# A change to a kernel

A Trainium2 kernel in raw Bass. Each change is traced through the code before it is run; then its result is given, and at the end why.

## The inputs

From the reference program:

~~~python
kernel_name = 'mk_xattn_ffn_d2_seqx_r4_7e9017'
~~~

The reference program's inputs, by name, type and shape:

~~~text
x: float32 [16, 512, 256]
ctx_1024: float32 [16, 64, 256]
mask_Bx1xSxS2_fk0: float32 [16, 1, 512, 64]
mask_Bx1xSxS2_ik1: int32 [16, 1, 512, 64]
L0_xattn_Wq: float32 [256, 256]
L0_xattn_bq: float32 [256]
L0_xattn_Wk: float32 [256, 256]
L0_xattn_bk: float32 [256]
L0_xattn_Wv: float32 [256, 256]
L0_xattn_bv: float32 [256]
L0_xattn_Wo: float32 [256, 256]
L0_xattn_bo: float32 [256]
L0_ffn_w_gate: float32 [768, 256]
L0_ffn_w_up: float32 [768, 256]
L0_ffn_w_down: float32 [256, 768]
L1_xattn_Wo: float32 [256, 256]
L1_xattn_bo: float32 [256]
L1_ffn_gate_w: float32 [16, 256]
L1_ffn_e_bias: float32 [16]
L1_ffn_gate_proj: float32 [16, 128, 256]
L1_ffn_up_proj: float32 [16, 128, 256]
L1_ffn_down_proj: float32 [16, 256, 128]
L1_ffn_shared_gate_w: float32 [128, 256]
L1_ffn_shared_up_w: float32 [128, 256]
L1_ffn_shared_down_w: float32 [256, 128]
~~~

## The kernel

This version passes the check below. Parts that the changes do not touch are left out, as marked.

~~~python
from contextlib import ExitStack
import concourse.bass as bass
from concourse import mybir
P = 128
F32, F16, BF16 = mybir.dt.float32, mybir.dt.float16, mybir.dt.bfloat16
I32, I16, U16 = mybir.dt.int32, mybir.dt.int16, mybir.dt.uint16
ALU, ACT, AX = mybir.AluOpType, mybir.ActivationFunctionType, mybir.AxisListType
RMAX = bass.bass_isa.ReduceOp.max
B, S, D = 16, 512, 256
KEYS, HEADS, HD = 64, 16, 16
NT = B * S // P
TPB = S // P
KC = D // P
HPP = P // HD
PAIRS = HEADS // 2
VC = HD + 1
# ... lines 17 to 19 left out
NE, INTER = 16, 128
GROUPS, PER_GROUP, TOPK_GROUP, TOP_K, SCALING = 4, 4, 2, 4, 2.5
WS = 64.0
QMAX = 32767.0
EPS = 1e-5
PASSES = ((0, 0), (0, 1), (1, 0))
def bc(ap, axis, n):
    a = ap.unsqueeze(axis)
    shape = list(a.shape)
    shape[axis] = n
    return a.to_broadcast(shape)
class Tiles:
    def __init__(self, count, unroll, lead, depth):
        self.count, self.unroll, self.lead, self.depth = count, unroll, lead, depth
    def run(self, eng, step):
        for n in range(self.lead):
            step(n // self.unroll, n % self.unroll, lambda lag, n=n: 0 <= n - lag < self.count)
        with eng.Fori(self.lead // self.unroll, self.count // self.unroll) as r:
            for j in range(self.unroll):
                step(r, j, lambda lag: True)
        for n in range(self.count, self.count + self.depth):
            step(n // self.unroll, n % self.unroll, lambda lag, n=n: 0 <= n - lag < self.count)
def since(value, least=1):
    return not isinstance(value, int) or value >= least
def wait(eng, sem, value):
    if since(value):
        eng.wait_ge(sem, value)
class Chain:
    def __init__(self, eng, sem):
        self.eng, self.sem, self.n = eng, sem, 0
# ... lines 50 to 53 left out
class Stage:
    cleared = []
    def __init__(self, nc, name):
        self.nc, self.name, self.ctx, self.sems = nc, name, ExitStack(), []
# ... lines 58 to 61 left out
        for sem in self.sems:
            self.nc.gpsimd.sem_clear(sem)
        for sem in Stage.cleared:
# ... lines 65 to 67 left out
    def sb(self, name, shape, dt):
        return self.ctx.enter_context(self.nc.sbuf_tensor(f"{self.name}_{name}", shape, dt))
    def sem(self, name):
        self.sems.append(self.nc.alloc_semaphore(f"{self.name}_{name}"))
        return self.sems[-1]
def constants(nc, g):
    with Stage(nc, "const") as st:
        zeroed = st.sem("zeroed")
        written = st.sem("written")
        with nc.Block() as block:
            @block.gpsimd
            def _(pool):
# ... lines 80 to 82 left out
                nc.gpsimd.affine_select(out=g.ident32[:, :], in_=g.ident32[:, :], compare_op=ALU.not_equal,
                                        fill=1.0, base=0, pattern=[[-1, P]], channel_multiplier=1).then_inc(written, 1)
                nc.gpsimd.affine_select(out=g.head_mask[:, :, :], in_=g.head_mask[:, :, :], compare_op=ALU.is_ge,
                                        fill=0.0, base=0, pattern=[[-HD, HPP], [0, KEYS]],
                                        channel_multiplier=1).then_inc(written, 1)
                pool.wait_ge(written, 2)
                nc.gpsimd.affine_select(out=g.head_mask[:, :, :], in_=g.head_mask[:, :, :], compare_op=ALU.is_ge,
                                        fill=0.0, base=HD - 1, pattern=[[HD, HPP], [0, KEYS]],
# ... lines 91 to 96 left out
def finish_stats(nc, eng, g, side, sems):
    steps, var_ready, std_ready, done = sems
    if side == "act":
        eng.wait_ge(var_ready, 1)
        nc.scalar.activation(g.rstd[:, :], g.var[:, :], ACT.Sqrt).then_inc(std_ready, 1)
        return
    chain = Chain(eng, steps)
    even_m, even_v = g.stats[:, :, 1], g.stats[:, :, 2]
    odd_m, odd_v = g.stats[:, :, 4], g.stats[:, :, 5]
    chain(nc.vector.tensor_tensor(g.mean[:, :], even_m, odd_m, ALU.add))
    chain(nc.vector.tensor_scalar(g.mean[:, :], g.mean[:, :], 0.5, None, ALU.mult))
    chain(nc.vector.tensor_tensor(g.var[:, :], even_m, odd_m, ALU.subtract))
    chain(nc.vector.tensor_tensor(g.var[:, :], g.var[:, :], g.var[:, :], ALU.mult))
    chain(nc.vector.tensor_scalar(g.var[:, :], g.var[:, :], 0.25, EPS, ALU.mult, ALU.add))
    chain(nc.vector.tensor_tensor(g.rstd[:, :], even_v, odd_v, ALU.add))
# ... lines 112 to 118 stand in the diff
        ctx_parts = st.sb("ctx_parts", [P, 2, KC, B * KEYS], F16)
        w_raw = st.sb("w_raw", [P, 4, KC, D], F32)
        loaded = {k: st.sem(f"loaded_{k}") for k in ("ctx", "w", "bias", "ctx_dup")}
        x_loaded = [st.sem(f"x_loaded{b}") for b in range(B if layer == 0 else 0)]
        split_hi, split_lo = st.sem("split_hi"), st.sem("split_lo")
        zeroed, ones_set = st.sem("zeroed"), st.sem("ones_set")
# ... lines 125 to 135 stand in the diff
            targets = [wq, wo, wkv[:, 0], wkv[:, 1]]
        else:
            ctx_dup = st.sb("ctx_dup", [P, B, D], F32)
            k_parts = ctx_parts
            names = ["L1_xattn_WoT"]
            targets = [wo]
        NW = len(names)
        with nc.Block() as block:
            @block.sync
            def _(sp):
# ... lines 146 to 155 stand in the diff
                        sp.dma_start(v_bias[KEYS * e:KEYS * (e + 1)],
                                     bv[e:e + 1].to_broadcast([KEYS, PAIRS, HD])).then_inc(loaded["bias"], 16)
                    for b in range(B):
                        sp.dma_start(g.res[:, TPB * b:TPB * (b + 1), :],
                                     io["x"][b].rearrange("(t p) d -> p t d", p=P)).then_inc(x_loaded[b], 16)
                else:
# ... lines 162 to 170 stand in the diff
                    col = e * VC + HD
                    nc.gpsimd.memset(vbd[KEYS * e:KEYS * (e + 1), :, :, col:col + 1], 1.0).then_inc(ones_set, 1)
            @block.scalar
            def _(act):
                act.wait_ge(loaded["ctx"], 16)
                nc.scalar.copy(ctx_parts[:, 0], ctx_t[:, :, :]).then_inc(split_hi, 1)
                for n in range(NW):
                    act.wait_ge(loaded["w"], 16 * NW)
                    nc.scalar.mul(targets[n][:, 0], w_raw[:, n], WS).then_inc(split_hi, 1)
                if layer == 0:
                    for h in range(KC):
# ... lines 182 to 188 stand in the diff
            @block.tensor
            def _(pe):
                if layer:
# ... lines 192 to 201 left out
                for b in range(B):
                    if b >= 4:
                        pe.wait_ge(v_stored, 2 * (b - 3))
                    for e in range(2):
                        for k in range(KC):
                            w = [wkv[:, 1, i, k, :].rearrange("c (p e d) -> c e p d", e=2, d=HD)[:, e] for i in range(2)]
                            for i, (a, m) in enumerate(PASSES):
                                last = nc.tensor.matmul(ps[KEYS * e:KEYS * (e + 1), 4 + b % 4, 0:PAIRS * HD],
                                                        ctx_parts[:, a, k, KEYS * b:KEYS * (b + 1)], w[m],
                                                        start=(k == 0 and i == 0), stop=(k == KC - 1 and i == 2))
# ... lines 212 to 217 stand in the diff
                    dve.wait_ge(split_hi, n + 2)
# ... lines 219 to 225 stand in the diff
                        raw = w_raw[:, n, :, :].rearrange("p k n -> p (k n)")
                        nc.vector.tensor_scalar(raw, ps[:, n], 1.0 / WS, key_bias[:, h:h + 1], ALU.mult, ALU.add).then_inc(k_lo, 1)
                        dve.wait_ge(k_lo, 2 * n + 1)
                        nc.vector.tensor_tensor(k_parts[:, 1, h, 512 * c:512 * (c + 1)], raw,
                                                k_parts[:, 0, h, 512 * c:512 * (c + 1)], ALU.subtract).then_inc(k_lo, 1)
# ... lines 231 to 238 left out
                if layer == 0:
                    for b in range(B):
                        dve.wait_ge(v_product, b + 1)
                        for e in range(2):
                            rows = slice(KEYS * e, KEYS * (e + 1))
                            nc.vector.scalar_tensor_tensor(
                                vbd[rows, b, :, VC * e:VC * e + HD],
                                ps[rows, 4 + b % 4, 0:PAIRS * HD].rearrange("p (a d) -> p a d", d=HD), 1.0 / WS,
                                v_bias[rows], ALU.mult, ALU.add).then_inc(v_stored, 1)
# ... lines 248 to 253 left out
                else:
                    dve.wait_ge(loaded["ctx_dup"], 32)
                    for e in range(2):
                        rows = slice(KEYS * e, KEYS * (e + 1))
                        nc.vector.tensor_copy(vbd[rows, :, :, VC * e:VC * e + HD],
# ... lines 259 to 267 stand in the diff
        probs = st.sb("probs", [P, 4, HEADS, KEYS], F32)
        probs_t = st.sb("probs_t", [P, 2, PAIRS, P], F32)
        row_max = st.sb("row_max", [P, 4, HEADS], F32)
        row_sum = st.sb("row_sum", [P, 2, HEADS], F32)
        heads_out = st.sb("heads_out", [P, 2, D], F32)
# ... lines 273 to 279 stand in the diff
            mask = st.sb("mask", [P, TPB, KEYS], I32)
# ... lines 281 to 289 stand in the diff
        ps_s = ps[:, 1:3, :].rearrange("p a (h k) -> p (a h) k", k=KEYS)
# ... lines 291 to 343 stand in the diff
                                    last = nc.tensor.matmul(ps_q[:, m], wq[:, a, k, P * m:P * (m + 1)],
# ... lines 345 to 368 stand in the diff
                                                        start=(layer == 0 and i == 0), stop=(i == 2))
                        last.then_inc(s["scores"], 1)
# ... lines 371 to 489 stand in the diff
                        nc.vector.reciprocal(row_sum[:, slot], ps_v[:, :, HD]).then_inc(s["recip"], 1)
                        dve.wait_ge(s["recip"], u + 1)
# ... lines 492 to 501 stand in the diff
(M_H, M_G, M_U, M_V, M_O, S_H, INV_H, K_G, S_G, K_U, K_V, K_O, K_OUT, TMP, S_U, S_V) = range(16)
def col(g, c):
    return g.scal[:, c:c + 1]
# ... lines 505 to 510 left out
def ffn_prep(nc, g, io, w_gu, w_d, h_parts_t, scratch):
    NB = NI * D // QB
    WCOLS = NI * D
    with Stage(nc, "quant") as st:
        raw = scratch[:, 0:6 * WCOLS].bitcast(F32).rearrange("p (t n) -> p t n", t=3)
        ratio = scratch[:, 6 * WCOLS:8 * WCOLS].bitcast(F32)
        w_parts = scratch[:, 8 * WCOLS:10 * WCOLS].bitcast(F16).rearrange("p (a n) -> p a n", a=2)
        block_max = st.sb("block_max", [P, NB], F32)
# ... lines 519 to 531 stand in the diff
        with nc.Block() as block:
            @block.sync
            def _(sp):
                for n, name in enumerate(("w_gate", "w_up")):
                    sp.dma_start(raw[:, n].rearrange("p (i d) -> p i d", d=D),
                                 io[f"L0_ffn_{name}"].rearrange("(i p) d -> p i d", p=P)).then_inc(s["raw_loaded"], 16)
                sp.dma_start(raw[:, 2].rearrange("p (r i) -> p r i", r=KC),
                             io["L0_ffn_w_down"].rearrange("(r p) i -> p r i", p=P)).then_inc(s["raw_loaded"], 16)
                sp.wait_ge(s["raw_loaded"], 48)
            @block.gpsimd
            def _(pool):
                pool.wait_ge(s["row_peak"], 1)
                nc.gpsimd.partition_all_reduce(col(g, M_H), row_peak[:, :], P, RMAX).then_inc(s["all_peak"], 1)
# ... lines 545 to 556 stand in the diff
                    src = ps16[4 + n % 4][:, 0:FF]
                    part, q = (n % 4) // 2, n % 2
# ... lines 559 to 562 left out
                    nc.scalar.copy(dst, src).then_inc(s["w_stored"], 1)
                def step(r, j, live):
                    if live(0):
                        c = 2 * r + j
                        act.wait_ge(s["h_int"], c + 1)
                        wait(act, s["h_t"], c - 1)
                        nc.scalar.copy(h_split[:, j, 0], h_int[:, j]).then_inc(s["h_hi"], 1)
# ... lines 570 to 578 left out
            def _(pe):
# ... lines 580 to 592 left out
                def step(r, j, live):
                    if live(1):
                        c, slot = 2 * r + j - 1, (j - 1) % 2
                        pe.wait_ge(s["h_lo"], c + 1)
# ... lines 597 to 603 left out
                        last.then_inc(s["h_t"], 1)
                pipe.run(pe, step)
            @block.vector
            def _(dve):
# ... lines 608 to 615 stand in the diff
                    chain(nc.vector.tensor_reduce(block_max[:, :], blocks, AX.X, ALU.max, apply_absolute_value=True))
                    chain(nc.vector.tensor_scalar(block_step[:, :], block_max[:, :], 1.0 / 7.0, 1e-12, ALU.mult, ALU.max))
                    chain(nc.vector.reciprocal(block_inv[:, :], block_step[:, :]))
# ... lines 619 to 622 left out
                    if t:
                        dve.wait_ge(s["w_t"], 4 * t)
                    chain(nc.vector.tensor_scalar(w_parts[:, 0], ratio, WS, None, ALU.mult))
                    nc.vector.scalar_tensor_tensor(w_parts[:, 1], ratio, WS, w_parts[:, 0], ALU.mult,
                                                   ALU.subtract).then_inc(s["w_split"], 1)
# ... lines 628 to 644 left out
                        nc.vector.tensor_tensor(h_split[:, j, 1], h_int[:, j], h_split[:, j, 0], ALU.subtract).then_inc(s["h_lo"], 1)
# ... lines 646 to 653 left out
def ffn_peaks(nc, g, w_gu, h_parts_t):
    pipe = Tiles(NC, 1, 1, 0)
# ... lines 656 to 692 left out
def ffn_gate(nc, g, w_gu, h_parts_t, gate_int):
    pipe = Tiles(NC, 1, 1, 0)
# ... lines 695 to 720 left out
                        act.sem_inc(s["held"], 1)
# ... lines 722 to 753 left out
def ffn_up(nc, g, io, w_gu, h_parts_t, gate_int):
    pipe = Tiles(NC, 1, 1, 0)
    with Stage(nc, "up") as st:
# ... lines 757 to 761 left out
        stored = [st.sem(f"up_stored{n}") for n in range(PAIR_I)]
        s = {k: st.sem(k) for k in ("product", "up_int", "sig", "sig_int", "gate_int", "value", "peak", "row_peak",
                                    "all_peak", "steps")}
        with nc.Block() as block:
# ... lines 766 to 783 left out
            def _(act):
                def step(r, j, live):
                    for n in range(PAIR_I):
                        u = PAIR_I * r + n
                        wait(act, s["peak"], u - PAIR_I + 1)
                        nc.scalar.activation(sig[:, n], gate_int(n)[:, :, bass.ds(r * S, S)], ACT.Sigmoid,
                                             scale=col(g, S_G)).then_inc(s["sig"], 1)
# ... lines 791 to 793 left out
                        nc.scalar.activation(up_int[:, n], g.psum[:, 2 * n:2 * n + 2, :], ACT.Identity,
                                             scale=col(g, K_U)).then_inc(s["up_int"], 1)
# ... lines 796 to 827 left out
def ffn_down(nc, g, io, w_d, gate_int, res):
    pipe = Tiles(NC, 2, 2, 0)
    with Stage(nc, "down") as st:
        up_int = st.sb("up_int", [P, PAIR_I, 2, S], I16)
        o_int = st.sb("o_int", [P, PAIR_I, 2, S], I16)
        o_parts = st.sb("o_parts", [P, PAIR_I, 2, 2, S], F16)
# ... lines 834 to 877 left out
                    nc.vector.tensor_tensor(o_parts[:, n, 1], o_int[:, n], o_parts[:, n, 0], ALU.subtract).then_inc(s["o_lo"], 1)
# ... lines 879 to 904 left out
def moe_prep(nc, g, io, res, h_t):
    HT, LO = range(1, 3)
    NX = NE * NT
    pipe = Tiles(NT, 4, 8, LO)
    with Stage(nc, "route") as st:
        normed = st.sb("normed", [P, 4, D], F32)
# ... lines 911 to 913 left out
        scores = st.sb("scores", [P, NT, NE], F32)
# ... lines 915 to 923 left out
        sems = (st.sem("stat_steps"), st.sem("var_ready"), st.sem("std_ready"), st.sem("rstd_ready"))
        s = {k: st.sem(k) for k in ("loaded", "gate_hi", "gate_lo", "normed", "h_t", "h_hi", "h_lo", "logits",
                                    "logits_out", "scores", "steps")}
# ... lines 927 to 1032 left out
def moe(nc, g, io, res, h_t):
    WN = 2 * KC * INTER + D
    HALF = 2
    with Stage(nc, "moe") as st:
# ... lines 1037 to 1041 left out
        raw_loaded = [st.sem(f"raw_loaded{n}") for n in range(2)]
# ... lines 1043 to 1161 left out
def build(nc, io, upto=99):
    Stage.cleared = []
    with ExitStack() as ctx:
        def sb(name, shape, dt):
            return ctx.enter_context(nc.sbuf_tensor(name, shape, dt))
        g = Shared()
        g.psum = ctx.enter_context(nc.psum_tensor("psum", [P, 8, 512], F32))
        g.ident32 = sb("ident32", [P, P], F32)
        g.ident16 = sb("ident16", [P, P], F16)
        g.identb = sb("identb", [P, P], BF16)
        g.head_mask = sb("head_mask", [P, HPP, KEYS], F16)
        g.stats = sb("stats", [P, NT, 6], F32)
# ... lines 1174 to 1180 stand in the diff
        g.scal = sb("scal", [P, 16], F32)
        g.res = sb("res", [P, NT, D], F32)
        wide = sb("wide", [P, NT * 2 * KC * P], F16)
        constants(nc, g)
        wide_rows = wide[:, :].bitcast(F32).rearrange("p (t d) -> p t d", d=D)
        res_words = g.res[:, :, :].rearrange("p t d -> p (t d)")
        shape = dict(a=2, b=B, m=KC, h=HPP)
        def attend(layer, res, kbd):
            with nc.sbuf_tensor(f"values{layer}", [P, B, PAIRS, 2 * VC], F32) as vbd:
# ... lines 1190 to 1193 left out
        with Stage(nc, "ffn") as st:
# ... lines 1195 to 1199 left out
            with nc.sbuf_tensor("w_gu", [P, 2, 2, KC, FF], F16) as w_gu:
# ... lines 1201 to 1210 left out
        with nc.sbuf_tensor("expert_w", [P, NE + 1, NT], F32) as g.expert_w:
            h_t = res_words.bitcast(F16).rearrange("p (a k n) -> p a k n", a=2, k=KC)
            moe_prep(nc, g, io, wide_rows, h_t)
            moe(nc, g, io, wide_rows, h_t)
def dump(nc, io, rows):
    with nc.semaphore("dumped") as sem, nc.Block() as block:
# ... lines 1217 to 1242 left out
def program(nc, arrays, upto=99):
    io = {k: nc.dram_tensor(k, v.shape, mybir.dt.from_np(v.dtype), kind="ExternalInput").ap() for k, v in arrays.items()}
    io["x1_spill"] = nc.dram_tensor("x1_spill", (P, B, TPB, D), F32, kind="Internal").ap()
    io["up_spill"] = nc.dram_tensor("up_spill", (P, NC, PAIR_I, 2, S), I16, kind="Internal").ap()
    if upto != 99:
        io["dbg"] = nc.dram_tensor("dbg", (P, NT, D), F32, kind="ExternalOutput").ap()
    io["out"] = nc.dram_tensor("out", (B, S, D), F32, kind="ExternalOutput").ap()
# ... lines 1250 to 1256 left out
    return run(nc, [arrays], core_ids=[0]).results[0]["out"]
~~~

## The check

Each version is built for the chip and then run in the instruction-level simulator with its race detector on. The run must end, and the outputs must be finite and agree with the reference within bounds. A version can fail by a data race, a semaphore race, a deadlock, NaN or inf, wrong values, a read of memory that it has not written, or a refusal by the build. The simulator fills memory that was never written with NaN and refuses most reads of bytes that still belong to an earlier tile.

## Change 1, to the kernel above

~~~diff
--- before.py
+++ after.py
@@ -112,7 +112,8 @@
     chain(nc.vector.tensor_scalar(g.rstd[:, :], g.rstd[:, :], 1.0 / D, None, ALU.mult))
     nc.vector.tensor_tensor(g.var[:, :], g.var[:, :], g.rstd[:, :], ALU.add).then_inc(var_ready, 1)
     eng.wait_ge(std_ready, 1)
-    nc.vector.reciprocal(g.rstd[:, :], g.rstd[:, :]).then_inc(done, 1)
+    chain(nc.vector.reciprocal(g.rstd[:, :], g.rstd[:, :]))
+    nc.vector.scalar_tensor_tensor(g.shift[:, :], g.mean[:, :], -1.0, g.rstd[:, :], ALU.mult, ALU.mult).then_inc(done, 1)
 def attention_prep(nc, g, io, layer, kbd, vbd, wq, wo):
     with Stage(nc, f"prep{layer}") as st:
         ctx_t = st.sb("ctx_t", [P, KC, B * KEYS], F32)
@@ -125,11 +126,16 @@
         k_product, k_hi, k_lo = st.sem("k_product"), st.sem("k_hi"), st.sem("k_lo")
         v_product, v_stored = st.sem("v_product"), st.sem("v_stored")
         stats_done = st.sem("stats_done")
+        out_bias = st.sb("out_bias", [1, D], F32)
+        bias_low = st.sb("bias_low", [1, D], F16)
+        bias_loaded, bias_zeroed, bias_hi = st.sem("bias_loaded"), st.sem("bias_zeroed"), st.sem("bias_hi")
+        bias_lo, bias_placed = st.sem("bias_lo"), st.sem("bias_placed")
         sems = (st.sem("stat_steps"), st.sem("var_ready"), st.sem("std_ready"), st.sem("rstd_ready"))
         ps = g.psum
         if layer == 0:
             wkv = st.sb("wkv", [P, 2, 2, KC, D], F16)
             v_bias = st.sb("v_bias", [P, PAIRS, HD], F32)
+            q_bias_raw = st.sb("q_bias_raw", [P, KC], F32)
             key_bias = st.sb("key_bias", [P, KC], F32)
             k_parts = st.sb("k_parts", [P, 2, KC, B * KEYS], F16)
             names = ["L0_xattn_Wq", "L0_xattn_Wo", "L0_xattn_Wk", "L0_xattn_Wv"]
@@ -146,10 +152,11 @@
                 sp.dma_start(ctx_t[:, :, :], io["ctx_T"].rearrange("(k p) n -> p k n", p=P)).then_inc(loaded["ctx"], 16)
                 for n, name in enumerate(names):
                     sp.dma_start(w_raw[:, n], io[name].rearrange("(k p) n -> p k n", p=P)).then_inc(loaded["w"], 16)
-                bo = io[f"L{layer}_xattn_bo"].rearrange("(a n) -> a n", a=1)
-                sp.dma_start(g.out_bias[:, :], bo.to_broadcast([P, D])).then_inc(loaded["bias"], 16)
+                sp.dma_start(out_bias[:, :], io[f"L{layer}_xattn_bo"].rearrange("(a n) -> a n", a=1)).then_inc(bias_loaded, 16)
+                sp.wait_ge(bias_lo, 1)
+                sp.dma_start(g.bias_rows[1:2, :], bias_low[:, :]).then_inc(bias_placed, 16)
                 if layer == 0:
-                    sp.dma_start(g.q_bias[:, :], io["L0_xattn_bq"].rearrange("(k p) -> p k", p=P), allow_slow_non_contiguous=True).then_inc(loaded["bias"], 16)
+                    sp.dma_start(q_bias_raw[:, :], io["L0_xattn_bq"].rearrange("(k p) -> p k", p=P), allow_slow_non_contiguous=True).then_inc(loaded["bias"], 16)
                     sp.dma_start(key_bias[:, :], io["L0_xattn_bk"].rearrange("(k p) -> p k", p=P), allow_slow_non_contiguous=True).then_inc(loaded["bias"], 16)
                     bv = io["L0_xattn_bv"].rearrange("(p e d) -> e p d", e=2, d=HD)
                     for e in range(2):
@@ -162,9 +169,11 @@
                     for e in range(2):
                         sp.dma_start(ctx_dup[KEYS * e:KEYS * (e + 1)],
                                      io["ctx"].rearrange("b k d -> k b d")).then_inc(loaded["ctx_dup"], 16)
-                sp.wait_ge(loaded["bias"], 16 * (5 if layer == 0 else 1))
+                sp.wait_ge(bias_placed, 16)
             @block.gpsimd
             def _(pool):
+                nc.gpsimd.memset(g.ones_rows[:, :], 1.0)
+                nc.gpsimd.memset(g.bias_rows[:, :], 0.0).then_inc(bias_zeroed, 1)
                 nc.gpsimd.memset(vbd[:, :, :, :], 0.0).then_inc(zeroed, 1)
                 pool.wait_ge(zeroed, 1)
                 for e in range(2):
@@ -182,7 +191,7 @@
                         for c in range(2):
                             n = 2 * h + c
                             act.wait_ge(k_product, n + 1)
-                            act.wait_ge(loaded["bias"], 16 * 5)
+                            act.wait_ge(loaded["bias"], 16 * 4)
                             nc.scalar.activation(k_parts[:, 0, h, 512 * c:512 * (c + 1)], ps[:, n], ACT.Identity,
                                                  bias=key_bias[:, h:h + 1], scale=1.0 / WS).then_inc(k_hi, 1)
                 finish_stats(nc, act, g, "act", sems)
@@ -212,6 +221,15 @@
                     last.then_inc(v_product, 1)
             @block.vector
             def _(dve):
+                dve.wait_ge(bias_loaded, 16)
+                dve.wait_ge(bias_zeroed, 1)
+                nc.vector.tensor_scalar(g.bias_rows[0:1, :], out_bias[:, :], WS, None, ALU.mult).then_inc(bias_hi, 1)
+                dve.wait_ge(bias_hi, 1)
+                nc.vector.scalar_tensor_tensor(bias_low[:, :], out_bias[:, :], WS, g.bias_rows[0:1, :], ALU.mult,
+                                               ALU.subtract).then_inc(bias_lo, 1)
+                if layer == 0:
+                    dve.wait_ge(loaded["bias"], 16 * 4)
+                    nc.vector.tensor_scalar(g.q_bias[:, :], q_bias_raw[:, :], WS, None, ALU.mult)
                 dve.wait_ge(split_hi, 1)
                 nc.vector.tensor_tensor(ctx_parts[:, 1], ctx_t[:, :, :], ctx_parts[:, 0], ALU.subtract).then_inc(split_lo, 1)
                 for n in range(NW):
@@ -219,7 +237,7 @@
                     nc.vector.scalar_tensor_tensor(targets[n][:, 1], w_raw[:, n], WS, targets[n][:, 0],
                                                    ALU.mult, ALU.subtract).then_inc(split_lo, 1)
                 if layer == 0:
-                    dve.wait_ge(loaded["bias"], 16 * 5)
+                    dve.wait_ge(loaded["bias"], 16 * 4)
                     for n in range(2 * KC):
                         h, c = n // 2, n % 2
                         dve.wait_ge(k_hi, n + 1)
@@ -259,9 +277,8 @@
                                               ctx_dup[rows].rearrange("p b (a e d) -> p b e a d", e=2, d=HD)[:, :, e])
                 finish_stats(nc, dve, g, "dve", sems)
 def attention(nc, g, io, layer, res, kbd, vbd, wq, wo):
-    LN, HT, QP, SC, SM, PT, AV, OT, OUT = range(9)
-    EX = SM
-    pipe = Tiles(NT, 4, 12, OUT)
+    LN, HT, QP, SC, MX, EX, PT, AV, OT, OUT, RES = range(11)
+    pipe = Tiles(NT, TPB, 12, RES)
     with Stage(nc, f"attn{layer}") as st:
         normed = st.sb("normed", [P, 2, D], F32)
         h_parts = st.sb("h_parts", [P, 4, 2, KC, P], F16)
@@ -273,7 +290,6 @@
         o_parts = st.sb("o_parts", [P, 2, 2, KC, P], F16)
         if layer == 0:
             q_parts = st.sb("q_parts", [P, 2, 2, KC, P], F16)
-            q_f32 = st.sb("q_f32", [P, KC, P], F32)
             fill = st.sb("fill", [P, HEADS, KEYS], F32)
             mask = st.sb("mask", [P, TPB, KEYS], F32)
         else:
@@ -281,9 +297,9 @@
             mask_fill = st.sb("mask_fill", [P, TPB, KEYS], BF16)
         mask_loaded = [st.sem(f"mask_loaded{t}") for t in range(TPB)]
         s = {k: st.sem(k) for k in (
-            "fill_ready", "normed", "h_t", "h_hi", "h_lo", "q", "q_hi", "q_f32", "q_lo", "scores",
-            "masked", "fill", "filled", "max", "shifted", "exp", "p_t", "p_t_out", "av", "recip", "heads", "o_t",
-            "o_hi", "o_lo", "projected", "bias", "residual", "stored")}
+            "normed", "h_t", "h_hi", "h_lo", "q", "q_hi", "q_lo", "scores", "mask_used", "fill", "filled", "max",
+            "shifted", "exp", "p_t", "p_t_out", "av", "recip", "heads", "o_t", "o_hi", "o_lo", "projected",
+            "residual", "stored", "held")}
         ps = g.psum
         ps_h = ps[:, 0, 0:D].rearrange("p (k n) -> p k n", k=KC)
         ps_q = ps[:, 7, 0:D].rearrange("p (k n) -> p k n", k=KC)
@@ -291,53 +307,62 @@
         ps_p = ps[:, 3:5, :].rearrange("p a (r q) -> p (a r) q", q=P)
         ps_v = ps[:, 5, 0:PAIRS * 2 * VC].rearrange("p (h c) -> p h c", c=VC)
         ps_o = ps[:, 6, 0:D].rearrange("p (k n) -> p k n", k=KC)
-        ps_y = ps[:, 6, D:2 * D]
+        ps_y = ps[:, 6, D:2 * D] if layer == 0 else ps[:, 7, 0:D]
+        exp_scale = 0.25 / WS if layer == 0 else 1.0 / 16.0
         with nc.Block() as block:
             @block.sync
             def _(sp):
                 by_tile = io[f"mask{layer}"].rearrange("(t p) k -> t p k", p=P)
                 for t in range(TPB):
                     sp.dma_start(mask[:, t], by_tile[t]).then_inc(mask_loaded[t], 16)
-                with sp.Fori(1, B) as c:
+                LATE = -(-RES // TPB) + 1
+                def load_masks(c):
                     for t in range(TPB):
-                        sp.wait_ge(s["masked" if layer == 0 else "fill_ready"], (c - 1) * TPB + t + 1)
+                        sp.wait_ge(s["mask_used" if layer == 0 else "fill"], (c - 1) * TPB + t + 1)
                         sp.dma_start(mask[:, t], by_tile[c * TPB + t]).then_inc(mask_loaded[t], 16)
+                def spill(c):
+                    sp.wait_ge(s["residual"], (c + 1) * TPB)
+                    sp.dma_start(io["x1_spill"][:, c], res[:, bass.ds(c * TPB, TPB), :]).then_inc(s["stored"], 16)
+                for c in range(1, LATE):
+                    load_masks(c)
+                with sp.Fori(LATE, B) as c:
+                    load_masks(c)
                     if layer == 0:
-                        sp.wait_ge(s["residual"], c * TPB)
-                        sp.dma_start(io["x1_spill"][:, c - 1], res[:, bass.ds((c - 1) * TPB, TPB), :]).then_inc(s["stored"], 16)
+                        spill(c - LATE)
                 if layer == 0:
-                    sp.wait_ge(s["residual"], B * TPB)
-                    sp.dma_start(io["x1_spill"][:, B - 1], res[:, (B - 1) * TPB:, :]).then_inc(s["stored"], 16)
+                    for c in range(B - LATE, B):
+                        spill(c)
                     sp.wait_ge(s["stored"], 16 * B)
             @block.gpsimd
             def _(pool):
                 def step(r, j, live):
                     n = TPB * r + j
-                    if live(HT):
-                        u = n - HT
-                        pool.wait_ge(s["normed"], u + 1)
-                        nc.gpsimd.tensor_tensor(res[:, u, :], res[:, u, :], g.out_bias[:, :], ALU.add).then_inc(s["bias"], 1)
-                    if layer == 0 and live(SM):
-                        u, slot = n - SM, (j - SM) % 4
+                    if live(MX):
+                        u, slot = n - MX, (j - MX) % 4
                         pool.wait_ge(s["max"], u + 1)
                         nc.gpsimd.tensor_tensor(probs[:, slot], probs[:, slot], bc(row_max[:, slot], 2, KEYS),
                                                 ALU.subtract).then_inc(s["shifted"], 1)
-                pipe.run(pool, step)
+                    if live(SC):
+                        u, slot = n - SC, (j - SC) % 4
+                        pool.wait_ge(s["fill"], u + 1)
+                        nc.gpsimd.tensor_tensor(probs[:, slot], probs[:, slot], fill[:, :, :], ALU.add).then_inc(s["filled"], 1)
+                if layer == 0:
+                    pipe.run(pool, step)
             @block.tensor
             def _(pe):
                 def step(r, j, live):
                     n = TPB * r + j
                     if live(HT):
-                        u = n - HT
+                        u, slot = n - HT, (j - HT) % 2
                         pe.wait_ge(s["normed"], u + 1)
                         wait(pe, s["h_lo"], u)
                         for k in range(KC):
-                            last = nc.tensor.transpose(ps_h[:, k], normed[:, (j - HT) % 2, P * k:P * (k + 1)], g.ident32[:, :])
+                            last = nc.tensor.transpose(ps_h[:, k], normed[:, slot, P * k:P * (k + 1)], g.ident32[:, :])
                         last.then_inc(s["h_t"], 1)
                     if layer == 0 and live(QP):
                         u = n - QP
                         pe.wait_ge(s["h_lo"], u + 1)
-                        wait(pe, s["q_f32"], u)
+                        wait(pe, s["q_lo"], u)
                         for m in range(KC):
                             for k in range(KC):
                                 for i, (a, b) in enumerate(PASSES):
@@ -345,24 +370,25 @@
                                                             h_parts[:, (j - QP) % 4, b, k], start=(k == 0 and i == 0),
                                                             stop=(k == KC - 1 and i == 2))
                         last.then_inc(s["q"], 1)
-                    if live(OUT):
-                        u = n - OUT
-                        pe.wait_ge(s["o_lo"], u + 1)
+                    if live(OT):
+                        u, slot = n - OT, (j - OT) % 2
+                        pe.wait_ge(s["heads"], u + 1)
+                        wait(pe, s["o_lo"], u)
+                        if layer == 0:
+                            wait(pe, s["residual"], u - 1)
                         for k in range(KC):
-                            for i, (a, b) in enumerate(PASSES):
-                                last = nc.tensor.matmul(ps_y, o_parts[:, (j - OUT) % 2, a, k], wo[:, b, k],
-                                                        start=(k == 0 and i == 0), stop=(k == KC - 1 and i == 2))
-                        last.then_inc(s["projected"], 1)
+                            last = nc.tensor.transpose(ps_o[:, k], heads_out[:, slot, P * k:P * (k + 1)], g.ident32[:, :])
+                        last.then_inc(s["o_t"], 1)
                     if live(SC):
                         u = n - SC
                         batch = r + (j - SC) // TPB
                         pe.wait_ge(s["q_lo" if layer == 0 else "h_lo"], u + 1)
-                        wait(pe, s["masked" if layer == 0 else "shifted"], u)
+                        wait(pe, s["mask_used" if layer == 0 else "shifted"], u)
                         q = q_parts[:, (j - SC) % 2] if layer == 0 else h_parts[:, (j - SC) % 4]
                         for m in range(KC):
                             out = ps[:, 1 + m, :]
                             if layer == 1:
-                                pe.wait_ge(s["fill_ready"], u + 1)
+                                pe.wait_ge(s["fill"], u + 1)
                                 nc.tensor.matmul(out, g.identb[:, :], bc(mask_fill[:, (j - SC) % 4], 1, HPP), start=True, stop=False)
                             for i, (a, b) in enumerate(PASSES):
                                 last = nc.tensor.matmul(out, q[:, a, m], kbd[:, b, batch, m],
@@ -371,119 +397,128 @@
                     if live(PT):
                         u, slot = n - PT, (j - PT) % 4
                         pe.wait_ge(s["exp"], u + 1)
-                        wait(pe, s["p_t_out"], u)
-                        for a in range(PAIRS):
-                            pair = probs[:, slot, 2 * a:2 * a + 2, :].rearrange("p h k -> p (h k)")
-                            last = nc.tensor.transpose(ps_p[:, a], pair, g.ident32[:, :])
-                        last.then_inc(s["p_t"], 1)
+                        for half in range(2):
+                            wait(pe, s["p_t_out"], 2 * u + half - 1)
+                            for a in range(PAIRS // 2 * half, PAIRS // 2 * (half + 1)):
+                                pair = probs[:, slot, 2 * a:2 * a + 2, :].rearrange("p h k -> p (h k)")
+                                last = nc.tensor.transpose(ps_p[:, a], pair, g.ident32[:, :])
+                            last.then_inc(s["p_t"], 1)
                     if live(AV):
-                        u = n - AV
+                        u, slot = n - AV, (j - AV) % 2
                         batch = r + (j - AV) // TPB
-                        pe.wait_ge(s["p_t_out"], u + 1)
+                        pe.wait_ge(s["p_t_out"], 2 * u + 2)
                         wait(pe, s["heads"], u)
                         for a in range(PAIRS):
                             last = nc.tensor.matmul(ps_v[:, 2 * a:2 * a + 2, :].rearrange("p h c -> p (h c)"),
-                                                    probs_t[:, (j - AV) % 2, a], vbd[:, batch, a], start=True, stop=True)
+                                                    probs_t[:, slot, a], vbd[:, batch, a], start=True, stop=True)
                         last.then_inc(s["av"], 1)
-                    if live(OT):
-                        u = n - OT
-                        pe.wait_ge(s["heads"], u + 1)
-                        wait(pe, s["residual"], u)
+                    if live(OUT):
+                        u, slot = n - OUT, (j - OUT) % 2
+                        pe.wait_ge(s["o_lo"], u + 2 if layer == 0 and live(OT) else u + 1)
+                        if layer == 1 or not live(OT):
+                            wait(pe, s["residual"], u)
+                        nc.tensor.matmul(ps_y, g.ones_rows[:, :], g.bias_rows[:, :], start=True, stop=False)
                         for k in range(KC):
-                            last = nc.tensor.transpose(ps_o[:, k], heads_out[:, (j - OT) % 2, P * k:P * (k + 1)], g.ident32[:, :])
-                        last.then_inc(s["o_t"], 1)
+                            for i, (a, b) in enumerate(PASSES):
+                                last = nc.tensor.matmul(ps_y, o_parts[:, slot, a, k], wo[:, b, k],
+                                                        start=False, stop=(k == KC - 1 and i == 2))
+                        last.then_inc(s["projected"], 1)
                 pipe.run(pe, step)
             @block.scalar
             def _(act):
                 def step(r, j, live):
                     n = TPB * r + j
                     if live(HT):
-                        u = n - HT
+                        u, slot = n - HT, (j - HT) % 4
                         act.wait_ge(s["h_t"], u + 1)
                         wait(act, s["q" if layer == 0 else "scores"], u - 3)
-                        nc.scalar.copy(h_parts[:, (j - HT) % 4, 0], ps_h[:, :, :]).then_inc(s["h_hi"], 1)
+                        nc.scalar.copy(h_parts[:, slot, 0], ps_h[:, :, :]).then_inc(s["h_hi"], 1)
                     if layer == 0 and live(QP):
-                        u = n - QP
-                        act.wait_ge(s["q_f32"], u + 1)
+                        u, slot = n - QP, (j - QP) % 2
+                        act.wait_ge(s["q"], u + 1)
                         wait(act, s["scores"], u - 1)
-                        nc.scalar.copy(q_parts[:, (j - QP) % 2, 0], q_f32[:, :, :]).then_inc(s["q_hi"], 1)
+                        for m in range(KC):
+                            last = nc.scalar.activation(q_parts[:, slot, 0, m], ps_q[:, m], ACT.Identity, bias=g.q_bias[:, m:m + 1])
+                        last.then_inc(s["q_hi"], 1)
+                    if live(OT):
+                        u, slot = n - OT, (j - OT) % 2
+                        act.wait_ge(s["o_t"], u + 1)
+                        wait(act, s["projected"], u - 1)
+                        nc.scalar.copy(o_parts[:, slot, 0], ps_o[:, :, :]).then_inc(s["o_hi"], 1)
                     if live(EX):
                         u, slot = n - EX, (j - EX) % 4
                         act.wait_ge(s["shifted"], u + 1)
-                        nc.scalar.activation(probs[:, slot], probs[:, slot], ACT.Exp,
-                                             scale=0.25 if layer == 0 else 1.0 / 16.0).then_inc(s["exp"], 1)
+                        nc.scalar.activation(probs[:, slot], probs[:, slot], ACT.Exp, scale=exp_scale).then_inc(s["exp"], 1)
+                    if live(LN):
+                        u, slot = n, j % 2
+                        wait(act, s["h_t"], u - 1)
+                        if since(u - 1):
+                            act.sem_inc(s["held"], 1)
+                        nc.scalar.activation(normed[:, slot], res[:, u, :], ACT.Identity, bias=g.shift[:, bass.ds(u, 1)],
+                                             scale=g.rstd[:, bass.ds(u, 1)]).then_inc(s["normed"], 1)
                     if live(PT):
-                        u = n - PT
-                        act.wait_ge(s["p_t"], u + 1)
+                        u, slot = n - PT, (j - PT) % 2
                         wait(act, s["av"], u - 1)
-                        nc.scalar.copy(probs_t[:, (j - PT) % 2], ps_p[:, :, :]).then_inc(s["p_t_out"], 1)
-                    if live(OT):
-                        u = n - OT
-                        act.wait_ge(s["o_t"], u + 1)
-                        wait(act, s["projected"], u - 1)
-                        nc.scalar.copy(o_parts[:, (j - OT) % 2, 0], ps_o[:, :, :]).then_inc(s["o_hi"], 1)
+                        for half in range(2):
+                            pairs = slice(PAIRS // 2 * half, PAIRS // 2 * (half + 1))
+                            act.wait_ge(s["p_t"], 2 * u + half + 1)
+                            nc.scalar.copy(probs_t[:, slot, pairs], ps_p[:, pairs]).then_inc(s["p_t_out"], 1)
                 pipe.run(act, step)
             @block.vector
             def _(dve):
                 def step(r, j, live):
                     n = TPB * r + j
-                    if live(LN):
-                        u = n
-                        wait(dve, s["h_t"], u - 1)
-                        nc.vector.tensor_scalar(normed[:, j % 2], res[:, u, :], g.mean[:, bass.ds(u, 1)], g.rstd[:, bass.ds(u, 1)],
-                                                ALU.subtract, ALU.mult).then_inc(s["normed"], 1)
+                    if live(RES):
+                        u = n - RES
+                        dve.wait_ge(s["projected"], u + 1)
+                        nc.vector.scalar_tensor_tensor(res[:, u, :], ps_y, 1.0 / WS, res[:, u, :], ALU.mult,
+                                                       ALU.add).then_inc(s["residual"], 1)
+                    if layer == 0 and live(MX):
+                        u, slot = n - MX, (j - MX) % 4
+                        dve.wait_ge(s["filled"], u + 1)
+                        nc.vector.tensor_reduce(row_max[:, slot], probs[:, slot], AX.X, ALU.max).then_inc(s["max"], 1)
                     if layer == 1 and live(LN):
                         u, slot = n, j % 4
                         dve.wait_ge(mask_loaded[slot], 16 * r + 16)
                         wait(dve, s["scores"], u - 3)
                         nc.vector.tensor_scalar(mask_fill[:, slot], mask[:, slot], 0.0, -1e20, ALU.is_equal,
-                                                ALU.mult).then_inc(s["fill_ready"], 1)
+                                                ALU.mult).then_inc(s["fill"], 1)
                     if live(HT):
                         u, slot = n - HT, (j - HT) % 4
                         dve.wait_ge(s["h_hi"], u + 1)
                         nc.vector.tensor_tensor(h_parts[:, slot, 1], ps_h[:, :, :], h_parts[:, slot, 0], ALU.subtract).then_inc(s["h_lo"], 1)
                     if layer == 0 and live(QP):
-                        u = n - QP
-                        dve.wait_ge(s["q"], u + 1)
-                        wait(dve, s["q_lo"], u)
+                        u, slot = n - QP, (j - QP) % 2
+                        dve.wait_ge(s["q_hi"], u + 1)
                         for m in range(KC):
-                            last = nc.vector.tensor_scalar(q_f32[:, m], ps_q[:, m], 1.0 / WS, g.q_bias[:, m:m + 1],
-                                                           ALU.mult, ALU.add)
-                        last.then_inc(s["q_f32"], 1)
-                    if live(OUT):
-                        u = n - OUT
-                        dve.wait_ge(s["projected"], u + 1)
-                        dve.wait_ge(s["bias"], u + 1)
-                        nc.vector.scalar_tensor_tensor(res[:, u, :], ps_y, 1.0 / WS, res[:, u, :], ALU.mult,
-                                                       ALU.add).then_inc(s["residual"], 1)
+                            last = nc.vector.scalar_tensor_tensor(q_parts[:, slot, 1, m], ps_q[:, m], g.q_bias[:, m:m + 1],
+                                                                  q_parts[:, slot, 0, m], ALU.add, ALU.subtract)
+                        last.then_inc(s["q_lo"], 1)
+                    if live(OT):
+                        u, slot = n - OT, (j - OT) % 2
+                        dve.wait_ge(s["o_hi"], u + 1)
+                        nc.vector.tensor_tensor(o_parts[:, slot, 1], ps_o[:, :, :], o_parts[:, slot, 0], ALU.subtract).then_inc(s["o_lo"], 1)
+                    if live(RES):
+                        u = n - RES
                         dve.wait_ge(s["residual"], u + 1)
                         nc.vector.bn_stats(g.stats[:, u, :], res[:, u, :])
                     if live(SC):
                         u, slot = n - SC, (j - SC) % 4
                         dve.wait_ge(s["scores"], u + 1)
-                        wait(dve, s["p_t"], u - 3)
+                        wait(dve, s["p_t"], 2 * (u - 3))
+                        t = probs[:, slot]
                         if layer == 0:
                             batch = r + (j - SC) // TPB
                             dve.wait_ge(mask_loaded[slot], 16 * batch + 16)
-                            t = probs[:, slot]
-                            nc.vector.tensor_tensor(t, ps_s[:, :, :], bc(mask[:, slot], 1, HEADS), ALU.mult).then_inc(s["masked"], 1)
-                            dve.wait_ge(s["masked"], u + 1)
+                            nc.vector.tensor_tensor(t, ps_s[:, :, :], bc(mask[:, slot], 1, HEADS), ALU.mult).then_inc(s["mask_used"], 1)
+                            dve.wait_ge(s["mask_used"], u + 1)
                             wait(dve, s["filled"], u)
-                            nc.vector.tensor_scalar(fill[:, :, :], t, 0.0, -4e9, ALU.is_equal, ALU.mult).then_inc(s["fill"], 1)
-                            dve.wait_ge(s["fill"], u + 1)
-                            nc.vector.tensor_tensor(t, t, fill[:, :, :], ALU.add).then_inc(s["filled"], 1)
-                            dve.wait_ge(s["filled"], u + 1)
-                            nc.vector.tensor_reduce(row_max[:, slot], t, AX.X, ALU.max).then_inc(s["max"], 1)
+                            nc.vector.tensor_scalar(fill[:, :, :], t, 0.0, -1e9 / exp_scale, ALU.is_equal, ALU.mult).then_inc(s["fill"], 1)
                         else:
                             nc.vector.tensor_reduce(row_max[:, slot], ps_s[:, :, :], AX.X, ALU.max).then_inc(s["max"], 1)
                             dve.wait_ge(s["max"], u + 1)
-                            nc.vector.tensor_tensor(probs[:, slot], ps_s[:, :, :], bc(row_max[:, slot], 2, KEYS),
+                            nc.vector.tensor_tensor(t, ps_s[:, :, :], bc(row_max[:, slot], 2, KEYS),
                                                     ALU.subtract).then_inc(s["shifted"], 1)
-                    if layer == 0 and live(QP):
-                        u = n - QP
-                        dve.wait_ge(s["q_hi"], u + 1)
-                        nc.vector.tensor_tensor(q_parts[:, (j - QP) % 2, 1], q_f32[:, :, :], q_parts[:, (j - QP) % 2, 0],
-                                                ALU.subtract).then_inc(s["q_lo"], 1)
                     if live(AV):
                         u, slot = n - AV, (j - AV) % 2
                         dve.wait_ge(s["av"], u + 1)
@@ -492,10 +527,6 @@
                         wait(dve, s["o_t"], u - 1)
                         nc.vector.tensor_tensor(heads_out[:, slot].rearrange("p (h d) -> p h d", d=HD), ps_v[:, :, 0:HD],
                                                 bc(row_sum[:, slot], 2, HD), ALU.mult).then_inc(s["heads"], 1)
-                    if live(OT):
-                        u, slot = n - OT, (j - OT) % 2
-                        dve.wait_ge(s["o_hi"], u + 1)
-                        nc.vector.tensor_tensor(o_parts[:, slot, 1], ps_o[:, :, :], o_parts[:, slot, 0], ALU.subtract).then_inc(s["o_lo"], 1)
                 pipe.run(dve, step)
 NC = B
 PAIR_I = NI // 2
@@ -519,13 +550,12 @@
         block_step = st.sb("block_step", [P, NB], F32)
         block_inv = st.sb("block_inv", [P, NB], F32)
         w_int = st.sb("w_int", [P, WCOLS], I16)
-        shift = st.sb("shift", [P, NT], F32)
         peaks = st.sb("peaks", [P, NC], F32)
         row_peak = st.sb("row_peak", [P, 1], F32)
         h_int = st.sb("h_int", [P, 2, TPB, D], I16)
         h_split = st.sb("h_split", [P, 2, 2, TPB, D], F16)
         sems = (st.sem("stat_steps"), st.sem("var_ready"), st.sem("std_ready"), st.sem("rstd_ready"))
-        s = {k: st.sem(k) for k in ("raw_loaded", "steps", "w_split", "w_t", "w_stored", "shift", "applied",
+        s = {k: st.sem(k) for k in ("raw_loaded", "steps", "w_split", "w_t", "w_stored", "applied",
                                     "peak", "row_peak", "all_peak", "h_int", "h_hi", "h_lo", "h_t", "h_stored")}
         pipe = Tiles(NC, 2, 2, 1)
         ps16 = [g.psum[:, b, :].bitcast(F16) for b in range(8)]
@@ -545,12 +575,12 @@
             @block.scalar
             def _(act):
                 finish_stats(nc, act, g, "act", sems)
-                act.wait_ge(s["shift"], 1)
+                act.wait_ge(sems[3], 1)
                 with act.Fori(0, NC) as c:
                     for t in range(TPB):
                         u = c * TPB + t
                         last = nc.scalar.activation(g.res[:, u, :], g.res[:, u, :], ACT.Identity,
-                                                    bias=shift[:, bass.ds(u, 1)], scale=g.rstd[:, bass.ds(u, 1)])
+                                                    bias=g.shift[:, bass.ds(u, 1)], scale=g.rstd[:, bass.ds(u, 1)])
                     last.then_inc(s["applied"], 1)
                 for n in range(12):
                     act.wait_ge(s["w_t"], n + 1)
@@ -608,8 +638,6 @@
                 finish_stats(nc, dve, g, "dve", sems)
                 dve.wait_ge(sems[3], 1)
                 chain = Chain(dve, s["steps"])
-                chain(nc.vector.scalar_tensor_tensor(shift[:, :], g.mean[:, :], -1.0, g.rstd[:, :], ALU.mult, ALU.mult))
-                dve.sem_inc(s["shift"], 1)
                 dve.wait_ge(s["raw_loaded"], 48)
                 for t in range(3):
                     blocks = raw[:, t].rearrange("p (b q) -> p b q", q=QB)
@@ -1174,7 +1202,9 @@
         g.mean = sb("mean", [P, NT], F32)
         g.var = sb("var", [P, NT], F32)
         g.rstd = sb("rstd", [P, NT], F32)
-        g.out_bias = sb("out_bias", [P, D], F32)
+        g.shift = sb("shift", [P, NT], F32)
+        g.ones_rows = sb("ones_rows", [32, P], F16)
+        g.bias_rows = sb("bias_rows", [32, D], F16)
         g.q_bias = sb("q_bias", [P, KC], F32)
         wq = sb("wq", [P, 2, KC, D], F16)
         wo = sb("wo", [P, 2, KC, D], F16)
~~~

### Trace

1. Hunks in order.
 - `finish_stats`: `reciprocal` now chained; a `scalar_tensor_tensor` writes `g.shift` and increments `done`.
 - `attention_prep`: `out_bias`, `bias_low`, `q_bias_raw` and five `bias_*` semaphores; bias split into rows 0 and 1 of `g.bias_rows`; `loaded["bias"]` total 5 to 4; `g.q_bias` scaled by `WS`.
 - `attention`: eleven lags (LN 0, HT 1, QP 2, SC 3, MX 4, EX 5, PT 6, AV 7, OT 8, OUT 9, RES 10); `q_f32` and the Pool bias add gone; layer 1 `ps_y` in bank 7; SP loads masks and spills with `LATE`; Pool takes the fill add; PE, ACT and DVE reordered; `p_t` and `p_t_out` count halves.
 - `ffn_prep`: local `shift` and its semaphore gone.
 - `build`: `g.shift`, `g.ones_rows`, `g.bias_rows` added, `g.out_bias` removed.

2. `g.shift` = (mean * -1) * rstd. It reads `rstd` after the chained reciprocal, so the Vector page's stale same-engine read needs the chain's wait. `Chain.__call__` is left out, but the neighbouring dependent lines rest on it. `done` is now on the later instruction, and ACT in `ffn_prep` waits `sems[3]`, which is that `done`. The removed first chain call leaves a fresh `Chain` whose count starts at 0. Ordered.

3. Does the bias preparation hang? SP issues the `out_bias` load, then stops at `bias_lo`. DVE starts with `bias_loaded` 16 and `bias_zeroed` 1, the latter from Pool's second memset, which waits on nothing. DVE writes row 0, waits `bias_hi`, writes `bias_low`, increments `bias_lo`. SP continues. In layer 0 four loads (q, k, two v) then give 64 = 16 * 4, which both ACT and DVE wait for. In layer 1 no such load exists and no wait asks for one. No cycle.

4. Who writes the 32 rows of `bias_rows` first? Pool zeros them all before `bias_zeroed`; DVE writes partition 0 after it; SP's DMA writes partition 1 after `bias_lo`, thus after the zeroing. SP ends on `bias_placed` 16. `ones_rows` is memset ahead of the instruction that increments `bias_zeroed`, and `q_bias` is written on DVE ahead of later DVE work; both are read only in the next block. DMA is F16 to F16, without a cast. Engine operands start at partition 0. Legal.

5. Values. `wq` carries 64, so `ps_q + 64*bq` is 64q; scores carry 64; `exp_scale` is 0.25/64. The fill is -1e9/exp_scale, again -1e9 after scaling. `ones_rows` by `bias_rows` gives 64*bo high plus low, and `ps_y` is divided by `WS`. In layer 1 exp keeps 1/16. The arithmetic agrees.

6. Bank 6 in layer 0 holds both `ps_o` and `ps_y`. Could PE write while DVE or ACT reads? At step n=20: OT is tile 12, waits `o_lo` 12 and `residual` 11, so tiles 0..10 have left `ps_y`; the last OUT (step 19) was tile 10. Then OUT is tile 11 and waits `o_lo` 11+2=13, so tile 12's `ps_o` has been read by ACT and DVE. n=71: OT 63, OUT 62 waits 64. n=72: OT dead, OUT 63 waits `o_lo` 64 and `residual` 63. The bias matmul has `start=True`, and no transpose comes between it and the accumulating ones; the PSUM page's rule on a second `first_mm` is kept.

7. Does the `o_lo` wait inside a step deadlock? PE at OUT has already issued HT, QP, OT, SC, PT, AV of step 20. DVE reaches OT 12 after RES 10 (`projected` 11, step 19), MX 16 (`filled` 17), HT 19, QP 18. `filled` 17 is Pool's SC of tile 16 at step 19, after DVE's `fill` 17 in step 19. QP 18 needs ACT `q_hi`, which needs PE QP and `scores` 17, tiles to 16, issued at step 19. ACT OT 12 needs `projected` 11, step 19. Every chain of these waits ends at the same step's earlier PE work or at step 19.

8. The rest of the rotation at n=20. ACT LN 20 waits `h_t` 19, so `normed` slot 0's tile 18 is read. ACT EX 15 needs `shifted` 16, Pool's step 19. PE PT 14 needs `exp` 15, ACT's step 19. PE AV 13 needs `p_t_out` 28, ACT PT 13 at step 19. PE `heads` 13 for OT 12 is DVE AV 12 at step 19. Progress holds.

9. Halves of bank 3 and 4: eight pairs of 128 floats, so half 0 is bank 3, half 1 bank 4. PE tile u half 0 waits 2u-1, which includes tile u-1 half 0; half 1 waits 2u. For u=0 the values -1 and 0 emit nothing. `probs` reuse waits `p_t` 2(u-3), both halves of tile u-4. `probs_t` waits `av` u-1. Sound.

10. `probs`, `fill`, `row_max` across DVE and Pool: DVE multiplies, waits `mask_used`, waits `filled` u before rewriting the single `fill`; Pool adds after `fill` u+1; DVE reduces after `filled`; Pool subtracts after `max`; ACT follows `shifted`. `row_max` slot reuse: DVE's SC of tile u already waited for tile u-4's transposes, which follow its subtract. PE overwrites banks 1 and 2 after `mask_used` u, and the fill reads SBUF only. Closed.

11. Bank 7. Layer 0: ACT reads after `q`, DVE after `q_hi`, PE rewrites after `q_lo` u. Layer 1: no QP, so `ps_y` is alone; OUT waits `residual` u, written by DVE's first act of the step from step 19's `projected`. `q_parts` slots wait `scores` u-1; `o_parts` slots wait `projected` u-1.

12. SP: `LATE` = 3+1 = 4. Loads c=1..3, then c=4..15 with spills 0..11, then 12..15: 16 spills, 256 on `stored`. At c=4 the spill waits `residual` 4, tile 3 at step 13; the next load, for tile 20, is needed at step 23. c=15: spill 11 waits 48, tile 47 at step 57, while its masks are already issued. No stall cycle. Layer 1 frees masks by `fill`, one per tile.

13. Edges: lead 12 covers RES 10 and is a multiple of 4; depth 10 ends at n=73, RES of tile 63. `res` tile u is read by ACT before `normed`, far ahead of its DVE rewrite through `projected`. Layer 1 runs no Pool work and no wait there needs `filled`. `held` is incremented and never waited on.

14. No fault was found. The riskiest new access is PE's bias matmul into bank 6 beside `ps_o`, closed by `pe.wait_ge(s["o_lo"], u + 2 if layer == 0 and live(OT) else u + 1)`. Left-out lines of `Stage` and `Chain` leave some doubt. The forecast is that this version passes.

Verdict before the run: it passes the check (chance of passing: 83 in 100).

### Result

The version passed the check.

## Why change 1 passed

A near version deadlocked:

~~~text
DeadlockException: Deadlock detected!
simulate(): machine quiescent with 7 timeline(s) still parked — deadlock:
  Core 0: SP waits for DVE, DVE waits for SP.
  The program has branches, so an instruction said to be still to come may never run.
  Core 0: SP is stuck at I-10509 (FusedRegOps, just before kernel.py:324): attn0_residual (Sem168) is 2 and must be >= 4. DVE I-2537 (TensorScalarPtr, kernel.py:467) would add 1, but comes 10 instructions after I-2510, where DVE is stuck; 13 more instructions would add to it.
[cut]
~~~

From that version to this one:

~~~diff
--- before.py
+++ after.py
@@ -316,14 +316,21 @@
                 for t in range(TPB):
                     sp.dma_start(mask[:, t], by_tile[t]).then_inc(mask_loaded[t], 16)
-                with sp.Fori(1, B) as c:
+                LATE = -(-RES // TPB) + 1
+                def load_masks(c):
                     for t in range(TPB):
                         sp.wait_ge(s["mask_used" if layer == 0 else "fill"], (c - 1) * TPB + t + 1)
                         sp.dma_start(mask[:, t], by_tile[c * TPB + t]).then_inc(mask_loaded[t], 16)
+                def spill(c):
+                    sp.wait_ge(s["residual"], (c + 1) * TPB)
+                    sp.dma_start(io["x1_spill"][:, c], res[:, bass.ds(c * TPB, TPB), :]).then_inc(s["stored"], 16)
+                for c in range(1, LATE):
+                    load_masks(c)
+                with sp.Fori(LATE, B) as c:
+                    load_masks(c)
                     if layer == 0:
-                        sp.wait_ge(s["residual"], c * TPB)
-                        sp.dma_start(io["x1_spill"][:, c - 1], res[:, bass.ds((c - 1) * TPB, TPB), :]).then_inc(s["stored"], 16)
+                        spill(c - LATE)
                 if layer == 0:
-                    sp.wait_ge(s["residual"], B * TPB)
-                    sp.dma_start(io["x1_spill"][:, B - 1], res[:, (B - 1) * TPB:, :]).then_inc(s["stored"], 16)
+                    for c in range(B - LATE, B):
+                        spill(c)
                     sp.wait_ge(s["stored"], 16 * B)
             @block.gpsimd
@@ -409,5 +416,5 @@
                         u, slot = n - OUT, (j - OUT) % 2
                         pe.wait_ge(s["o_lo"], u + 2 if layer == 0 and live(OT) else u + 1)
-                        if layer == 1:
+                        if layer == 1 or not live(OT):
                             wait(pe, s["residual"], u)
                         nc.tensor.matmul(ps_y, g.ones_rows[:, :], g.bias_rows[:, :], start=True, stop=False)
~~~

The place that could break most easily is SP's queue, which both loads masks and spills residual rows. With `RES` at lag 10, `residual` 4 needs tile 3, at step 13. DVE's `SC` block (lag 3) needs tile 8's mask at step 11.

The near version looped `with sp.Fori(1, B) as c`. After loading batch 1 it ran `sp.wait_ge(s["residual"], c * TPB)`, that is 4, ahead of batch 2's masks. At step 11 DVE has added `residual` for tiles 0 and 1, then stops in `SC` of tile 8. There `mask_loaded[0]` must reach 16 * 2 + 16 = 48, while two loads give 32.

The message agrees: `attn0_residual` "is 2 and must be >= 4", and "SP waits for DVE, DVE waits for SP". It does not print DVE's wait at I-2510, but `mask_loaded` is the only semaphore in this block that SP raises and DVE waits for, so it is the mask wait.

The line that keeps this version clear of that deadlock is `LATE = -(-RES // TPB) + 1`, which is 4, used in `spill(c - LATE)`. The first spill wait, again `residual` 4, now follows the masks of tiles 16 to 19. Tile 20's mask is needed only at step 23. The diff's other line, `if layer == 1 or not live(OT):`, only adds a PE wait in layer 0, at step 72, so it has no part in ending this deadlock; it keeps tile 63's bias matmul from overwriting `ps_y` before tile 62 has been read. The deciding rule comes from the code: one queue runs its waits in order, so a load behind a wait cannot help to satisfy that wait.

On a chip. No chip run of this version is shown, and a pass in the simulator leaves that open.

The trace in hindsight. The forecast was right. Step 12 decided it: it found `LATE` = 4, the first spill wait met at step 13 and tile 20's mask needed at step 23, so the cycle that the near version ran into cannot form. Its count of 12 spills in the loop and 4 after it, 256 on `stored`, is correct.



Step 14 named PE's bias matmul into bank 6, closed by the `o_lo` wait, as the riskiest access; step 12 had already closed the place where the near version broke. Step 2 rested on the left-out `Chain` lines, and step 14 kept a doubt about `Stage` and `Chain`; the pass settles both for the simulator only.

To carry over. When a pipeline's last stage is moved to a longer lag, recheck every queue that both feeds an early stage and waits on the last one. Work out the step at which its wait is met and the step at which the next load behind that wait is needed.
